# A change to a kernel

A Trainium2 kernel in raw Bass. Each change is traced through the code before it is run; then its result is given, and at the end why.

## The inputs

From the reference program:

~~~python
kernel_name = 'mk_cond_seq_d1_seqx_r2_a3c5b6'
~~~

The reference program's inputs, by name, type and shape:

~~~text
x: float32 [2, 2048, 576]
cond_1152: float32 [2, 576]
L0_cond_w_mod: float32 [576, 3456]
L0_cond_b_mod: float32 [3456]
L0_cond_w_qkv: float32 [576, 1728]
L0_cond_b_qkv: float32 [1728]
L0_cond_g_q: float32 [36]
L0_cond_g_k: float32 [36]
L0_cond_w_proj: float32 [576, 576]
L0_cond_b_proj: float32 [576]
L0_cond_w1: float32 [576, 2304]
L0_cond_b1: float32 [2304]
L0_cond_w2: float32 [2304, 576]
L0_cond_b2: float32 [576]
~~~

## The kernel

This version passes the check below. Parts that the changes do not touch are left out, as marked.

~~~python
import concourse.bass as bass
import numpy as np
from concourse import mybir
from collections import namedtuple
from contextlib import ExitStack
F32 = mybir.dt.float32
F16 = mybir.dt.float16
F32R = mybir.dt.float32r
BF16 = mybir.dt.bfloat16
I32 = mybir.dt.int32
ALU = mybir.AluOpType
ACT = mybir.ActivationFunctionType
AX = mybir.AxisListType
B, N, H = 2, 2048, 576
# ... lines 15 to 18 left out
P = 128
# ... lines 20 to 25 left out
NT = N // P
GH = 4
NG = NH // GH
# ... lines 29 to 33 left out
SP = 112
FT = MLP // P
PAIRS = FT // 2
# ... lines 37 to 40 left out
HALF = H // 2
BLOCK = FT * HALF
WS = 64.0
STEPS = NT // 2
UNITS = GH * NCH
LAG = 3
# ... lines 47 to 51 left out
LOW_AT = LAG + 1
# ... lines 53 to 60 left out
class Start:
# ... lines 62 to 64 left out
    def __init__(self, nc, ctx, keep, place, ps, wq, xhi, x, c, w_mod, b_mod, w_qkv, b_qkv, g_q, g_k, b2, gates_dram):
        sb = lambda n, s, d, at: place("st_" + n, s, d, at)
        sem = lambda n: ctx.enter_context(nc.semaphore("st_" + n))
# ... lines 68 to 78 left out
        self.cT, self.eT, self.rT = (sb(n, [P, KC, B], F32, 158080 + 64 * i) for i, n in enumerate(("cT", "eT", "rT")))
# ... lines 80 to 84 left out
        later = self.later = [sb(f"later{g}", [P, QK, N // 2], F32, at) for g, at in ((2, 127232), (3, 75520))]
        self.word = [[t[:, i, N // 4:N // 4 + self.COLS] for i in range(self.SLICED)] for t in later]
        self.word_hi = [t[:, QK - 1, N // 4:N // 4 + self.COLS // 2].bitcast(F16) for t in later]
# ... lines 88 to 129 left out
    def store_gates(self, sp):
        sp.wait_ge(self.gates_ready, 2)
        rows = self.gates_dram.rearrange("(b v n) -> b v n", b=B, v=3)
        for v, q, part in ((0, 0, 0), (1, 96, 0), (2, 96, 1)):
            for b in range(B):
                sp.dma_start(rows[b:b + 1, v, :], self.gate_rows[q + 16 * b:q + 16 * b + 1, part, :]).then_inc(self.gates_stored, 16)
# ... lines 136 to 145 left out
    def load_words(self, sp, n):
        g = self.AHEAD + n
        tail, bias = self.of_group(self.w_qkv[KF * P:H, :], g), self.of_group(bcast(self.b_qkv, 0, KT), g)
        part = lambda i, p0, p1: self.word[n][i][p0:p1, :].rearrange("p (t n) -> p t n", t=3)
        for k in range(KF):
            sp.dma_start(part(k, 0, P), self.of_group(self.w_qkv[k * P:(k + 1) * P, :], g)).then_inc(self.w_loaded, 16)
        for p0, i, src in ((0, KF, tail), (KT, KF, tail), (0, KC, tail), (KT, KC, bias)):
            sp.dma_start(part(i, p0, p0 + KT), src).then_inc(self.w_loaded, 16)
# ... lines 154 to 244 left out
    def lower(self, out, src, hi):
        return self.nc.vector.scalar_tensor_tensor(out=out, in0=src, scalar=WS, in1=hi, op0=ALU.mult, op1=ALU.subtract)
# ... lines 247 to 255 left out
    def slice_at(self, G, u, late=0):
# ... lines 257 to 303 left out
def attention_mlp(nc, keep, place, x, c, w_mod, b_mod, w_qkv, b_qkv, g_q, g_k, b2, sums_dram, den_dram, rden_dram, mods_dram, out, halves,
                  w_proj, b_proj, w1, b1, w2, gates_dram):
    with ExitStack() as ctx:
        sem = lambda n: ctx.enter_context(nc.semaphore("at_" + n))
        xf = x.rearrange("b n h -> (b n) h")
        GROUPS = B * NG
        TILES = (GROUPS - 1) * NT
# ... lines 311 to 319 left out
        sb = lambda n, s, d, at: place("at_" + n, s, d, at)
        wq = sb("wq", [P, 10, 3 * H], F16, 0)
        xhi = sb("xhi", [P, KC, N], F16, 34560)
        xlo = sb("xlo", [P, KC, N], F16, 55040)
        qk_even = sb("qk_even", [P, QK, N], F16, 75520)
        v32 = sb("v32", [P, 2 * NT, GH, RW], F32, 108288)
        qk_odd = sb("qk_odd", [P, QK, N], F16, 127232)
        stk = sb("stk", [P, 2, TPC, QK, P], F16, 127232)
# ... lines 328 to 336 left out
        v16 = sb("v16", [P, 2, 2 * SPLITS, RW], F16, 199232)
        oT = sb("oT", [VW, CH], F32, 201856)
        tstk = sb("tstk", [P, QK, P], F16, 203904)
# ... lines 340 to 344 left out
        diag = sb("diag", [P, P], F16, 209984)
# ... lines 346 to 352 left out
        ps = ctx.enter_context(nc.psum_tensor("at_ps", [P, 8, 512], F32))
# ... lines 354 to 366 left out
        scores_ready, exp_done, pv_done = sem("scores"), sem("exp"), sem("pv")
        oT_ready, oT_stored = sem("oT"), sem("oT_stored")
        rounded, low_p_ready, low_p_used = sem("rounded"), sem("low_p"), sem("low_p_used")
# ... lines 370 to 373 left out
        n_rows, n_hole, n_scaled, n_hat, n_hi, n_lo, n_turned = (
            sem("n_" + n) for n in ("rows", "hole", "scaled", "hat", "hi", "lo", "turned"))
# ... lines 376 to 378 left out
        slices = ([(w_proj[k * P:min((k + 1) * P, H), :], 2, [halves.wp[h, k * P:min((k + 1) * P, H), :].rearrange("p (a n) -> p a n", a=2) for h in range(2)])
                   for k in range(KC)] +
                  [(b_proj.unsqueeze(0), 2, [halves.wp[h, H:H + 1, :].rearrange("p (a n) -> p a n", a=2) for h in range(2)])] +
                  [(w1[k * P:min((k + 1) * P, H), f * P:(f + n) * P], n, w1_places(halves.w1, k, f, n)) for f, n in ((0, 5), (5, 4), (9, 5), (14, 4)) for k in range(KC)])
# ... lines 383 to 388 left out
        SPLIT_UNITS = (GROUPS - 1) * UNITS
        splits_before = lambda U: min(U, SPLIT_UNITS) * SPLITS
        ends = Ends(t_mm, t_yn, t_stored, scores_ready, pv_done, exp_done, oT_ready, oT_stored, low_p_used, splits_before(GROUPS * UNITS))
        start = Start(nc, ctx, keep, place, ps, wq, xhi, x, c, w_mod, b_mod, w_qkv, b_qkv, g_q, g_k, b2, gates_dram)
        rest = Mlp(nc, ctx, keep, place, ps, ends, x, sums_dram, den_dram, rden_dram, out, halves, b1, w2, gates_dram)
        hole, hole_later = [qkT[(HATS_IN + 1) % 2], qkT[HATS_IN % 2], qkT[HATS_IN % 2]], [start.later[HATS_IN % 2], start.later[1 - HATS_IN % 2], start.later[1 - HATS_IN % 2]]
        hat_hi, hat_lo = ([t[:, e, HOLE:N] for t in hole] for e in range(2))
        hat_rows = [[t[:, e:e + 2, at:at + HALF] for t, e, at in zip(hole_later, es, (HOLE // 2, c, HOLE // 2))] for es, c in (((2, 4, 2), 0), ((4, 4, 4), HALF))]
# ... lines 397 to 412 left out
        def _(sp):
# ... lines 414 to 447 left out
            def store_sums(G, u):
# ... lines 449 to 452 left out
                for part, p0 in ((0, 0), (1, HP)):
                    sp.dma_start(sums_dram[part, bass.ds(C, 1), bass.ds(h * HD, HD), :].rearrange("c d t -> (c d) t"),
                                 oT[p0:p0 + HD, :]).then_inc(oT_stored, 16)
                    sp.dma_start(den_dram[part, bass.ds(C, 1), bass.ds(h, 1), :].rearrange("c h t -> (c h) t"),
# ... lines 457 to 463 left out
            def store_slice(i):
                src, _, places = slices[i]
                for to, part in zip(places, word_of(i)[1:]):
                    sp.dma_start(to, part[0:src.shape[0]]).then_inc(w_stored, 16)
            def unit(G, u):
# ... lines 469 to 472 left out
                if G in HAT_GROUPS and u == 0:
                    sp.wait_ge(scores_ready, G * UNITS * STEPS)
                    both = start.later[G % 2][:, 2:6, HOLE // 2:HOLE // 2 + HALF]
                    sp.dma_start(both, bcast(mods_dram.rearrange("v (a n) -> (v a) n", a=2), 0, P)).then_inc(n_rows, 16)
                    load_hat(hat_in(G, 1)[1])
                if G == HATS_IN and u == LATE_FROM:
                    sp.wait_ge(scores_ready, (G * UNITS + UNITS // 2) * STEPS)
                    for i, row in enumerate((scale_row[1], shift_row[1])):
# ... lines 481 to 484 left out
                        sp.wait_ge(n_lo, NT + 1)
                    else:
                        sp.wait_ge(w_low, i)
                        store_slice(i - 1)
                    if i < SLICES:
                        src = slices[i][0]
                        sp.dma_start(xy[0:src.shape[0], 0:src.shape[1]], src).then_inc(w_loaded, 16)
                if G == 1 and u == 0:
                    sp.wait_ge(scores_ready, UNITS * STEPS)
                    sp.wait_ge(start.w_loaded, 16 * 8)
                    start.load_words(sp, 1)
                if G < GROUPS - 1:
                    sp.wait_ge(t_low, U + 2)
                    sp.wait_ge(t_high, 2 * U + 3)
                    if G in HAT_GROUPS and u == HOLE // P:
                        sp.wait_ge(n_turned, 32 * (HAT_FIRST[1] if G == HATS_IN else NT) + 32)
                    sp.dma_start_transpose(qkT[(G + 1) % 2][:, :, bass.ds(u * P, P)],
# ... lines 502 to 507 stand in the diff
                    load_row(2 * u - UNITS + 1)
                if G == GROUPS - 2 and u == rest.DEN_IN:
                    rest.load_den(sp, 0)
                if G == GROUPS - 2 and u == UNITS - 1:
                    rest.store_rden(sp, 0)
                if G == GROUPS - 1:
# ... lines 514 to 520 stand in the diff
                        load_hat(r + 1)
                    for part, whole in ((hat_hi, xhi), (hat_lo, xlo)):
                        sp.dma_start_transpose(whole[:, :, r * P:(r + 1) * P], part[hat_in(G, u)[2]]).then_inc(n_turned, 16)
            for G in range(GROUPS):
                for u in range(UNITS):
                    unit(G, u)
            store_sums(GROUPS - 1, UNITS - 1)
            sp.wait_ge(oT_stored, OS * (GROUPS * UNITS + OT))
            rest.sync(sp)
        @block.gpsimd
        def _(pool):
            def head(Hh):
                part, h, a = (Hh // GH) % 2, Hh % GH, Hh % 2
                if Hh == 0:
                    pool.wait_ge(raw_ready, RAWS)
                    pool.wait_ge(v_blank, 1)
                else:
                    pool.wait_ge(exp_done, (Hh * NCH - 1) * STEPS + 3)
                if Hh >= 2:
                    pool.wait_ge(low_p_used, (Hh - 1) * NCH * SPLITS)
                rows = v32[:, part * NT + 2 * SPLIT[0]:part * NT + 2 * SPLIT[-1] + 2, h, :]
# ... lines 542 to 599 left out
            for U in range(GROUPS * UNITS):
# ... lines 601 to 618 left out
                if G == GROUPS - 1:
                    rest.gpsimd_early(pool, u)
            rest.gpsimd(pool)
        @block.scalar
        def _(act):
# ... lines 624 to 634 left out
            def keep_sums(U):
                act.wait_ge(low_p_used, splits_before(U))
                act.wait_ge(pv_done, U * STEPS + 1)
# ... lines 638 to 653 left out
            def unit(G, u):
# ... lines 655 to 658 left out
                tail, fresh = G < GROUPS - 1, G < GROUPS - 2 or (G == GROUPS - 2 and not at_end)
                row = (G % 2) * NT if at_end else ((G + 1) % 2) * NT + u + 1
                for s in range(STEPS):
                    n = U * STEPS + s
                    act.wait_ge(scores_ready, n + 1)
                    V, t = divmod(n - NP, STEPS)
# ... lines 665 to 691 left out
                    if G == GROUPS - 1:
                        rest.scalar_early(act, u, s)
# ... lines 694 to 720 left out
            def high(m):
# ... lines 722 to 727 left out
                part, heads = stk[:, t % 2, i0:i1, :, :], xc[:, t % 2, i0:i1, :, :]
                act.copy(part[:, :, :, 1:1 + HD], heads).then_inc(high_ready, 1)
                act.copy(part[:, :, 0:GH, 1 + 2 * HD:SW], heads[:, :, 0:GH, :])
                act.copy(part[:, :, GH:QK, 1 + HD:1 + 2 * HD], heads[:, :, GH:QK, :]).then_inc(high_ready, 1)
# ... lines 732 to 790 left out
            for G in range(GROUPS):
                for u in range(UNITS):
                    unit(G, u)
            keep_sums(GROUPS * UNITS)
            rest.scalar(act)
        @block.vector
        def _(dve):
# ... lines 798 to 810 left out
            def tile_low(X):
                dve.wait_ge(t_high, 2 * X + 2)
                for e, at in ((0, 1 + HD), (GH, 1 + 2 * HD)):
                    last = nc.vector.tensor_tensor(tstk[:, e:e + GH, at:at + HD], txc[:, e:e + GH, :], tstk[:, e:e + GH, 1:1 + HD], ALU.subtract)
# ... lines 815 to 819 left out
            def round_p(U, s):
                n = split_number(U, s)
                dve.wait_ge(exp_done, U * STEPS + s + 3)
                if n >= NZ:
                    V, k = divmod(n - NZ, SPLITS)
                    dve.wait_ge(pv_done, V * STEPS + SPLIT[k] + 2)
                    dve.wait_ge(low_p_ready, n - NZ + 1)
                nc.vector.tensor_copy(pr[:, n % NZ, :], p[:, s % NP, :]).then_inc(rounded, 1)
            def low_p(U, s):
                n = split_number(U, s)
                dve.wait_ge(rounded, n + 1)
                if n >= NL:
                    dve.wait_ge(low_p_used, n - NL + 1)
                nc.vector.tensor_tensor(rest_of_p[:, n % NL, :], p[:, s % NP, :], pr[:, n % NZ, :].bitcast(F32), ALU.subtract).then_inc(low_p_ready, 1)
            def stats_row(G, u, s):
                half = UNITS // 2
                if G == STATS_IN and isinstance(u, int) and u >= half and s in (4, 5):
                    return 2 * (u - half)
                if isinstance(u, int) and s in (0, 1) and half < G * UNITS + u <= UNITS:
                    return 2 * (G * UNITS + u - half) - 1
# ... lines 840 to 854 left out
            def unit(G, u):
# ... lines 856 to 859 left out
                tail, fresh = G < GROUPS - 1, G < GROUPS - 2 or (G == GROUPS - 2 and not at_end)
                for s in range(STEPS):
                    n = U * STEPS + s
# ... lines 863 to 879 left out
                    if r is not None and s % 4 == 0:
                        dve.wait_ge(n_loaded, 16 * r + 16)
                        for h in range(2):
                            last = nc.vector.bn_stats(nstats[:, h, :], xy[:, h * HALF:(h + 1) * HALF])
# ... lines 884 to 901 left out
                    if G == GROUPS - 2 and isinstance(u, int) and u == rest.INVERT_IN and s == 2:
                        rest.invert_den(dve, 0)
                    if G == GROUPS - 1:
                        rest.vector_early(dve, u, s)
                        rest.vector_blocks(dve, u, s)
# ... lines 907 to 912 left out
            for n, (s_, credit) in enumerate(((exp_done, 2), (pv_done, 1), (oT_ready, OT), (oT_stored, OS * OT), (g_max, 1),
# ... lines 914 to 916 left out
            rest.credits()
            def stats_of(t):
# ... lines 919 to 923 left out
                for i in range(TPC):
                    for h in range(2):
                        last = nc.vector.bn_stats(stats[:, i, h, :], xin[:, (t % 2) * TPC + i, h * HALF:(h + 1) * HALF])
# ... lines 927 to 932 left out
            def normalise(t, tiles=range(TPC)):
# ... lines 934 to 936 left out
                for i in tiles:
                    for c0, c1, at in ((0, H, 0), (KF * P, H, H)):
                        last = nc.vector.tensor_scalar(y[:, i, at:at + c1 - c0], xin[:, (t % 2) * TPC + i, c0:c1], mv[:, i, 0:1],
# ... lines 940 to 963 left out
            def low(m):
                t, i0, i1 = PARTS[m][0:3]
                part = stk[:, t % 2, i0:i1, :, :]
                dve.wait_ge(high_ready, 2 * m + 1)
                for e, at in ((0, 1 + HD), (GH, 1 + 2 * HD)):
                    last = nc.vector.tensor_tensor(part[:, :, e:e + GH, at:at + HD], xc[:, t % 2, i0:i1, e:e + GH, :],
                                                   part[:, :, e:e + GH, 1:1 + HD], ALU.subtract)
# ... lines 971 to 1037 left out
            for G in range(GROUPS):
# ... lines 1039 to 1052 left out
            rest.vector(dve)
        @block.tensor
        def _(pe):
            def scores(G, U, h, qc, s):
                pe.wait_ge(exp_done, U * STEPS + s + 1)
# ... lines 1058 to 1064 left out
                last.then_inc(scores_ready, 1)
            def on_whole(U, s):
                V, t = divmod(U * STEPS + s - LAG, STEPS)
# ... lines 1068 to 1070 left out
            def sums(U, s):
                G, h = U // UNITS, U % UNITS // NCH
                pe.wait_ge(exp_done, U * STEPS + s + 3)
                for a in range(2):
                    last = nc.tensor.matmul(acc[a * HP:a * HP + RW, bank_of(U)], v32[:, (G % 2) * NT + 2 * s + a, h, :], p[:, s % NP, a * CH:(a + 1) * CH],
                                            start=(s == 0), stop=(s == STEPS - 1), skip_group_check=True)
# ... lines 1077 to 1086 left out
            def sums_low(U, s):
                Hh, k, n = U // NCH, SPLIT.index(s), split_number(U, s)
                pe.wait_ge(low_p_ready, n + 1)
                for a in range(2):
                    last = nc.tensor.matmul(acc[a * HP:a * HP + RW, bank_of(U)], v16[:, Hh % 2, 2 * k + a, :], rest_of_p[:, n % NL, a * CH:(a + 1) * CH],
                                            start=False, stop=(s == STEPS - 1), skip_group_check=True)
                last.then_inc(low_p_used, 1)
# ... lines 1094 to 1119 left out
            def product(t, i):
# ... lines 1121 to 1126 left out
                for n, (l, r) in enumerate(ops):
# ... lines 1128 to 1181 left out
            def attend(G, u):
                h, qc, U = u // NCH, u % NCH, G * UNITS + u
                at_end = u == UNITS - 1
                fresh = G < GROUPS - 2 or (G == GROUPS - 2 and not at_end)
                for s in range(STEPS):
# ... lines 1187 to 1197 left out
                    if s == LOW_AT and 0 < U <= SPLIT_UNITS:
                        for t in SPLIT:
                            sums_low(U - 1, t)
                    V, t = divmod(U * STEPS + s - LAG, STEPS)
# ... lines 1202 to 1207 left out
                    if G == GROUPS - 1:
                        rest.tensor_early(pe, u, s)
            for G in range(GROUPS):
                with pe.If(pe_unsafe > 0):
                    with pe.Fori(0, GH * NT) as n:
# ... lines 1213 to 1220 left out
                        pe.wait_ge(exp_done, G * UNITS * STEPS + 2)
# ... lines 1222 to 1233 left out
            for s in range(STEPS - LAG, STEPS):
                sums(GROUPS * UNITS - 1, s)
            rest.tensor(pe)
# ... lines 1237 to 1244 left out
def w1_places(w1, k, f, n):
    odd, at = divmod(f, FT // 2)
    of = lambda p0, p1, slot: w1[p0:p1, at:at + n, odd, slot, :]
    if k < KF:
        return of(0, P, k), of(0, P, KF + k)
    return tuple(of(side * KT, (side + 1) * KT, 2 * KF) for side in (odd, 1 - odd))
Halves = namedtuple("Halves", "wp w1 w2")
Ends = namedtuple("Ends", "t_mm t_yn t_stored scores_ready pv_done exp_done oT_ready oT_stored low_p_used all_splits")
class Mlp:
    UNITS_DONE = B * NG * UNITS
    TILES = (B * NG - 1) * NT
    CHUNKS = B * NCH
    DW = NH * N // P
    SLICES = KC + 1 + KC * 4
    DEN_IN, INVERT_IN = 12, 14
    MULTIPLY_IN, LOW_IN = ({u: k for k, u in enumerate(at)} for at in ((1, 3, 4, 5, 7), (2, 4, 5, 6, 8)))
    SUMS_AT = {2: 2, 4: 3, 5: 4}
    HIGH_IN = MULTIPLY_IN
    PROJECT_IN = {9 + i: i for i in range(TPC)}
    PROJECT_AT = (None, (0, 14), None, None, None, None, None, None)
# ... lines 1265 to 1271 stand in the diff
        sem = lambda n: ctx.enter_context(nc.semaphore("ml_" + n))
        self.nc, self.keep, self.ps, self.ends = nc, keep, ps, ends
        self.xf = x.rearrange("b n h -> (b n) h")
        self.outf = out.rearrange("b n h -> (b n) h")
        self.sums_dram, self.den_dram, self.rden_dram, self.gates_dram = sums_dram, den_dram, rden_dram, gates_dram
        self.halves, self.b1, self.w2 = halves, b1, w2
        self.wp = sb("wp", [P, 10, H], F16, 0)
        self.ring = sb("ring", [P, RING, BLOCK], F16, 11520)
        self.ohi = sb("ohi", [P, KC, CH], F16, 52992)
        self.olo = sb("olo", [P, KC, CH], F16, 58112)
        held = sb("held", [P, 2 * 3 * CH], F32, 63232)
        self.tok = held[:, 0:TPC * KC * P].rearrange("p (i n) -> p i n", i=TPC)
        self.slot = held[:, :].rearrange("p (s v n) -> p s v n", s=2, v=3)
        self.xhi = sb("xhi", [P, KC, CH], F16, 75520)
        self.xlo = sb("xlo", [P, KC, CH], F16, 80640)
        self.aff = sb("aff", [P, 2, CH], F32, 85760)
        self.gates = sb("gates", [P, B, 3, H], F32, 89856)
        self.part = sb("part", [P, 2, H], F32, 103680)
        self.x1 = sb("x1", [P, 2 * TPC, H], F32, 108288)
        self.hid = sb("hid", [P, 7, PAIRS, 2, CH // 2], F16, 126720)
        self.g32 = sb("g32", [P, 2, 2 * CH], F32, 191232)
# ... lines 1293 to 1302 stand in the diff
        self.b1col = sb("b1col", [P, FT], F32, 209408)
        self.held_loaded, self.x_loaded, self.stored = [sem("held_loaded0"), sem("held_loaded1")], sem("x_loaded"), sem("stored")
        self.den_loaded, self.rden_ready, self.rden_stored = sem("den_loaded"), sem("rden"), sem("rden_stored")
        self.added, self.den_added = sem("added"), sem("den_added")
        self.o_ready, self.ohi_ready, self.olo_ready = sem("o"), sem("ohi"), sem("olo")
        self.pair_ready, self.pair_taken, self.x1_ready = sem("pair"), sem("pair_taken"), sem("x1r")
        self.stats_ready, self.mv_ready, self.var_ready, self.rstd_ready, self.y_ready, self.x1b_ready = (
            sem("stats"), sem("mv"), sem("var"), sem("rstd"), sem("y"), sem("x1b"))
        self.xt_ready, self.aff_ready, self.xhi_ready, self.xlo_ready = (
            sem("xt"), sem("aff"), sem("xhi"), sem("xlo"))
        self.up_ready, self.gelu_done, self.mixed, self.hhi_ready, self.hlo_ready, self.out_ready = (
            sem("up"), sem("gelu"), sem("mixed"), sem("hhi"), sem("hlo"), sem("outr"))
        self.m_done, self.m_copied, self.down_step = sem("m_done"), sem("m_copied"), sem("down_step")
        self.ring_loaded = [sem(f"ring_loaded{n}") for n in range(RING)]
        self.w2_in_loaded, self.w2_step, self.w2_stored = (sem("w2_" + n) for n in ("in_loaded", "step", "stored"))
        self.gates_loaded, self.b1_loaded = sem("gates_loaded"), sem("b1_loaded")
        self.blank, self.wp_loaded = sem("blank"), sem("wp_loaded")
        self.first_stats, self.first_mv, self.first_var, self.first_rstd = sem("first_stats"), sem("first_mv"), sem("first_var"), sem("first_rstd")
# ... lines 1321 to 1331 left out
    def m_banks(self, idx):
        at = (0, 2, 4, 0, 2, 4, 2)[idx]
        return self.ps[:, at:at + 2, 0:HALF]
    def up_bank(self, f):
        return self.ps[:, (0, 1, 6, 7)[f % 4], :]
    def pair(self, r):
        return self.ps[:, 2 + 2 * (r % 2):4 + 2 * (r % 2), 0:HALF]
    @property
    def early_pair(self):
        return self.ps[:, 6:8, 0:HALF]
    def tr_bank(self, k):
        return self.ps[:, 6 + k % 2, :]
    def credits(self):
        for n, (s_, credit) in enumerate(((self.stored, 16), (self.gelu_done, 2), (self.xlo_ready, 1))):
            self.nc.vector.memset(self.keep.gate[:, 24 + n:25 + n], 0.0).then_inc(s_, credit)
    def load_sums(self, sp, J, ks):
        for k in ks:
            rows = P if k < KF else KT
            loaded = self.held_loaded[k % 2]
            if k >= 2:
                sp.wait_ge(self.olo_ready, J * KC + k - 1)
            for side in self.sides(k):
                for part in range(2):
                    sp.dma_start(self.slot[side:side + rows, k % 2, part, :],
                                 self.sums_dram[part, J:J + 1, k * P:k * P + rows, :].rearrange("c d t -> (c d) t")).then_inc(loaded, 16)
                for p0, p1, h, heads in head_rows(k):
                    den = self.rden_dram[J:J + 1, h:h + heads, :].rearrange("c h t -> (c h) t")
                    sp.dma_start(self.slot[side + p0:side + p1, k % 2, 2, :], bcast(den, 1, (p1 - p0) // heads)).then_inc(loaded, 16)
# ... lines 1360 to 1363 left out
    def load_wp(self, sp):
        wp, rows = self.wp, lambda half, r0, r1: self.halves.wp[half, r0:r1, :]
        for half in range(2):
            sp.dma_start(wp[:, half * KF:(half + 1) * KF, :], rows(half, 0, KF * P).rearrange("(k p) n -> p k n", p=P)).then_inc(self.wp_loaded, 16)
            sp.dma_start(wp[half * KT:(half + 1) * KT, 8, :], rows(half, KF * P, H)).then_inc(self.wp_loaded, 16)
        sp.wait_ge(self.blank, 1)
        sp.dma_start(wp[0:KT, 9, :], rows(0, KF * P, H)).then_inc(self.wp_loaded, 16)
        for half, row in ((0, 64), (1, 96)):
            sp.dma_start(wp[row:row + 1, 9, :], rows(half, H, H + 1)).then_inc(self.wp_loaded, 16)
    def load_block(self, sp, J, b):
        n = J * BLOCKS + b
        slot = n % RING
        if b >= RING:
            self.block_used(sp, J, b - RING)
        elif J:
            self.block_used(sp, J - 1, b + BLOCKS - RING)
        if b < W1_BLOCKS:
            width = min(FT - 4 * b, 4) * (2 * KF + 1) * P
            src = self.halves.w1.rearrange("p f a s n -> p (f a s n)")[:, b * 4 * (2 * KF + 1) * P:b * 4 * (2 * KF + 1) * P + width]
        else:
            width, src = BLOCK, self.halves.w2[B_OF[b - W1_BLOCKS]].rearrange("p j h n -> p (j h n)")
        sp.dma_start(self.ring[:, slot, 0:width], src).then_inc(self.ring_loaded[slot], 16)
    def block_used(self, sp, J, b):
        if b < W1_BLOCKS:
            sp.wait_ge(self.up_ready, J * FT + min(4 * b + 4, FT))
        else:
            sp.wait_ge(self.m_done, J * 7 + b - W1_BLOCKS + 1)
    def block(self, pe, J, b):
        n = J * BLOCKS + b
# ... lines 1393 to 1431 stand in the diff
            sp.dma_start(self.den[b][:, part * self.DW:(part + 1) * self.DW], self.den_half(self.den_dram[part], b)).then_inc(self.den_loaded, 16)
    def store_rden(self, sp, b):
        sp.wait_ge(self.rden_ready, b + 1)
        sp.dma_start(self.den_half(self.rden_dram, b), self.den[b][:, self.DW:2 * self.DW]).then_inc(self.rden_stored, 16)
    def sync_early(self, sp, u):
        ends = self.ends
        if u == 0:
            sp.wait_ge(ends.t_mm, self.TILES)
            sp.wait_ge(ends.t_stored, 16 * self.TILES + 16)
            sp.wait_ge(ends.scores_ready, (self.UNITS_DONE - UNITS) * STEPS)
            sp.wait_ge(self.rden_stored, 16)
            self.load_sums(sp, 0, (0, 1))
            self.load_wp(sp)
        if u == 1:
            sp.wait_ge(ends.pv_done, (self.UNITS_DONE - UNITS) * STEPS + 1)
            self.load_x(sp, 0)
            sp.dma_start(self.gates[:, :, :, :].rearrange("p b v n -> p (b v n)"), bcast(self.gates_dram, 0, P)).then_inc(self.gates_loaded, 16)
            with self.nc.allow_non_contiguous_dma(reason="a short vector"):
                for odd in range(2):
                    sp.dma_start(self.b1col.rearrange("p (f a) -> p f a", a=2)[:, :, odd],
                                 self.b1[odd * PAIRS * P:(odd + 1) * PAIRS * P].rearrange("(f p) -> p f", p=P)).then_inc(self.b1_loaded, 16)
        if u in self.SUMS_AT:
            self.load_sums(sp, 0, (self.SUMS_AT[u],))
        if u == 8:
            for b in range(RING):
                self.load_block(sp, 0, b)
        if u == UNITS - 1:
            sp.wait_ge(self.xt_ready, KC)
            self.load_sums(sp, 1, (0, 1))
    def sync(self, sp):
        quarter = lambda J, a, h: (self.outf[J * CH + a * CH // 2:J * CH + (a + 1) * CH // 2, h * HALF:(h + 1) * HALF].rearrange("(i p) n -> p i n", p=P),
                                   self.x1[:, (J % 2) * TPC + 2 * a:(J % 2) * TPC + 2 * a + 2, h * HALF:(h + 1) * HALF])
        def store(J):
            sp.wait_ge(self.out_ready, 4 * (J + 1))
            sp.dma_start(self.outf[J * CH:(J + 1) * CH, :].rearrange("(i p) n -> p i n", p=P),
                         self.x1[:, (J % 2) * TPC:(J % 2 + 1) * TPC, :]).then_inc(self.stored, 16)
        sp.wait_ge(self.ends.pv_done, self.UNITS_DONE * STEPS + 1)
        sp.wait_ge(self.w2_stored, 32 * PAIRS)
        self.load_den(sp, 1)
        for J in range(self.CHUNKS):
            more = J + 1 < self.CHUNKS
# ... lines 1473 to 1486 stand in the diff
            for b in range(6, BLOCKS):
                self.load_block(sp, J, b)
            if more:
                self.load_block(sp, J + 1, 0)
                if J + 2 < self.CHUNKS:
                    sp.wait_ge(self.xt_ready, (J + 2) * KC)
                    self.load_sums(sp, J + 2, (0, 1))
                for b in range(1, RING):
                    self.load_block(sp, J + 1, b)
        last = self.CHUNKS - 1
        for n, (a, h) in enumerate(((1, 0), (0, 1), (1, 1), (0, 0))):
            sp.wait_ge(self.out_ready, 4 * last + n + 1)
            sp.dma_start(*quarter(last, a, h)).then_inc(self.stored, 16)
        sp.wait_ge(self.stored, 16 * (self.CHUNKS + 4))
    def gpsimd_early(self, pool, u):
        if u == self.TURN_IN:
            for k in range(KC):
# ... lines 1504 to 1510 left out
    def gpsimd(self, pool):
        pool.wait_ge(self.gates_loaded, 16)
        for J in range(self.CHUNKS):
# ... lines 1514 to 1518 left out
            if J == 0:
                pool.wait_ge(self.ends.pv_done, self.UNITS_DONE * STEPS + 1)
# ... lines 1521 to 1525 left out
    def high_o(self, act, J, k):
        act.wait_ge(self.o_ready, J * KC + k + 1)
        act.copy(self.ohi[:, k, :], self.total(k)).then_inc(self.ohi_ready, 1)
# ... lines 1529 to 1540 left out
    def scalar_early(self, act, u, s):
        if u in self.HIGH_IN and s == 7:
            self.high_o(act, 0, self.HIGH_IN[u])
        if u == self.TURN_IN and s in self.AFFINE_AT:
            self.affine(act, 0, self.AFFINE_AT[s])
    def scalar(self, act):
        def gelu(J, f):
            m, n = J * FT + f, J * PAIRS + f // 2
# ... lines 1549 to 1551 left out
            act.activation(self.g32[:, n % 2, (f % 2) * CH:(f % 2 + 1) * CH], self.up_bank(f), ACT.Gelu_apprx_tanh, bias=self.b1col[:, f:f + 1],
                           scale=1.0 / WS).then_inc(self.gelu_done, 1)
        def high(J, j):
            n = J * PAIRS + j
            act.wait_ge(self.gelu_done, 2 * n + 2 + 2)
            act.copy(self.hid[:, 5:7, j, 0, :], self.quarters(n)[:, 0:4:3, :]).then_inc(self.hhi_ready, 1)
            act.wait_ge(self.mixed, 3 * n + 1)
            act.copy(self.hid[:, 0:2, j, 0, :], self.mix[:, 0:2, :]).then_inc(self.hhi_ready, 1)
            act.wait_ge(self.mixed, 3 * n + 3)
            act.copy(self.hid[:, 2:5, j, 0, :], self.mix[:, 2:5, :]).then_inc(self.hhi_ready, 1)
        def take(J, idx, out, rows, quarters):
            if rows:
                act.wait_ge(self.x1_ready, rows)
            if quarters:
                act.wait_ge(self.out_ready, quarters)
            act.wait_ge(self.m_done, 7 * J + idx + 1)
            act.copy(out, self.m_banks(idx)).then_inc(self.m_copied, 1)
        act.wait_ge(self.b1_loaded, 32)
# ... lines 1570 to 1575 stand in the diff
                high(J, j)
                if more and j in self.ADD_AT:
                    self.high_o(act, J + 1, self.ADD_AT[j])
            take(J, 0, self.part[:, 1, :].rearrange("p (i n) -> p i n", i=2), TPC * (J + 2) if more else TPC * (J + 1), 4 * J)
            take(J, 1, self.corner[:, :, :], 0, 4 * J)
            if more:
                for k in self.TURN_WITH[2]:
                    self.affine(act, J + 1, k)
            take(J, 3, self.corner[:, :, :], 0, 4 * J + 1)
            if more:
                for k in self.TURN_WITH[3] + self.TURN_WITH[4]:
                    self.affine(act, J + 1, k)
    def add_o(self, dve, J, k):
        dve.wait_ge(self.held_loaded[k % 2], 16 * (self.per_chunk[k % 2] * J + self.so_far[k]))
        self.nc.vector.tensor_tensor(self.total(k), self.total(k), self.slot[:, k % 2, 1, :], ALU.add).then_inc(self.added, 1)
    def multiply_o(self, dve, J, k):
        dve.wait_ge(self.added, J * KC + k + 1)
        self.nc.vector.tensor_tensor(self.total(k), self.total(k), self.slot[:, k % 2, 2, :], ALU.mult).then_inc(self.o_ready, 1)
    def low_o(self, dve, J, k):
        rows = P if k < KF else KT
        dve.wait_ge(self.ohi_ready, J * KC + k + 1)
        self.nc.vector.tensor_tensor(self.olo[0:rows, k, :], self.total(k)[0:rows, :], self.ohi[0:rows, k, :], ALU.subtract).then_inc(self.olo_ready, 1)
# ... lines 1598 to 1602 left out
    def vector_early(self, dve, u, s):
        if u == 0 and s == 2:
            dve.wait_ge(self.ends.t_mm, self.TILES)
            self.nc.vector.memset(self.wp[64:P, 9, :], 0.0).then_inc(self.blank, 1)
            self.nc.vector.memset(self.olo[64:P, KF, :], 1.0)
        if u in self.MULTIPLY_IN and s == 3:
            self.add_o(dve, 0, self.MULTIPLY_IN[u])
        if u in self.MULTIPLY_IN and s == 5:
            self.multiply_o(dve, 0, self.MULTIPLY_IN[u])
        if u in self.LOW_IN and s == 1:
            self.low_o(dve, 0, self.LOW_IN[u])
# ... lines 1614 to 1619 left out
        if u in self.NORMAL_IN:
# ... lines 1621 to 1623 left out
            if s == 1:
                dve.wait_ge(self.x1_ready, i + 1)
                for h in range(2):
                    last = self.nc.vector.bn_stats(self.stats[:, i, h, :], self.x1[:, i, h * HALF:(h + 1) * HALF])
# ... lines 1628 to 1631 left out
            if s == 5:
                dve.wait_ge(self.first_rstd, i + 1)
                row = self.x1[:, i, :]
                for c0, c1, at in ((0, H, 0), (KF * P, H, H)):
                    last = self.nc.vector.tensor_scalar(self.tok[:, i, at:at + c1 - c0], row[:, c0:c1], self.mv[:, i, 0:1],
# ... lines 1637 to 1643 left out
    def gate_part(self, dve, i, r, pair, b, v):
        dve.wait_ge(self.pair_ready, r + 1)
        gate = self.gates[:, b, v, :].rearrange("p (h n) -> p h n", h=2)
        self.nc.vector.tensor_tensor(self.part[:, i % 2, :].rearrange("p (h n) -> p h n", h=2), pair, gate, ALU.mult).then_inc(self.pair_taken, 1)
    def add_part(self, dve, J, i, r, after):
        row = self.x1[:, (J % 2) * TPC + i, :]
        dve.wait_ge(self.pair_taken, r + 1)
        self.nc.vector.tensor_tensor(row, row, self.part[:, i % 2, :], ALU.add).then_inc(after, 1)
# ... lines 1652 to 1654 left out
    def vector(self, dve):
# ... lines 1656 to 1659 left out
        def project(J, r0):
# ... lines 1661 to 1666 left out
            for i in range(TPC):
                for h in range(2):
                    last = nc.vector.bn_stats(self.stats[:, i, h, :], row(i)[:, h * HALF:(h + 1) * HALF])
# ... lines 1670 to 1676 left out
            for i in range(TPC):
                for c0, c1, at in ((0, H, 0), (KF * P, H, H)):
                    last = nc.vector.tensor_scalar(self.tok[:, i, at:at + c1 - c0], row(i)[:, c0:c1], self.mv[:, i, 0:1],
                                                   self.rstd[:, 1, i:i + 1], ALU.subtract, ALU.mult)
            last.then_inc(self.y_ready, 1)
        def hidden(J, j):
            n = J * PAIRS + j
            q, mix, hid = self.quarters(n), self.mix, self.hid
# ... lines 1685 to 1687 left out
            nc.vector.tensor_tensor(mix[:, 0:2, :], q[:, 0:2, :], bcast(q[:, 3, :], 1, 2), ALU.add).then_inc(self.mixed, 1)
            nc.vector.tensor_tensor(mix[:, 2:4, :], q[:, 1:3, :], q[:, 0:4:3, :], ALU.subtract).then_inc(self.mixed, 1)
            nc.vector.tensor_tensor(mix[:, 4, :], q[:, 0, :], q[:, 2, :], ALU.add).then_inc(self.mixed, 1)
# ... lines 1691 to 1693 left out
            nc.vector.tensor_tensor(hid[:, 0:2, j, 1, :], mix[:, 0:2, :], hid[:, 0:2, j, 0, :], ALU.subtract).then_inc(self.hlo_ready, 1)
            dve.wait_ge(self.hhi_ready, 3 * n + 3)
            nc.vector.tensor_tensor(hid[:, 2:5, j, 1, :], mix[:, 2:5, :], hid[:, 2:5, j, 0, :], ALU.subtract).then_inc(self.hlo_ready, 1)
        def down(J, turn):
            u, v = (self.part[:, n, :].rearrange("p (i n) -> p i n", i=2) for n in range(2))
# ... lines 1699 to 1702 left out
            def finish(of, n, a, h):
                cols = slice(h * HALF, (h + 1) * HALF)
# ... lines 1705 to 1722 left out
            dve.wait_ge(self.m_done, done + 4)
            dve.wait_ge(self.m_copied, 3 * J + 3)
            dve.wait_ge(self.down_step, step + 1)
            fold(u, u, M(3), ALU.add)
            low_x(3)
            dve.wait_ge(self.m_done, done + 5)
            fold(v, v, M(4), ALU.subtract)
            fold(c, c, M(4), ALU.add)
            finish(c, 8, 0, 1)
            low_x(4)
            dve.wait_ge(self.m_done, done + 6)
            fold(u, u, M(5), ALU.add)
            finish(u, 10, 1, 1)
            dve.wait_ge(self.m_done, done + 7)
            fold(v, v, M(6), ALU.add)
            finish(v, 12, 0, 0)
        dve.wait_ge(self.ends.oT_stored, OS * (self.UNITS_DONE + OT))
# ... lines 1740 to 1754 stand in the diff
    def turn_y(self, pe, J, ks):
        pe.wait_ge(self.y_ready, J + 1)
        for k in ks:
            if k >= 2 or J:
                pe.wait_ge(self.aff_ready, J * KC + k - 1 if k >= 2 else J * KC)
            for i in range(TPC):
                last = self.nc.tensor.transpose(self.tr_bank(k)[:, i * P:(i + 1) * P], self.tok[:, i, k * P:(k + 1) * P], self.keep.ident[:, :])
            last.then_inc(self.xt_ready, 1)
    def tensor_early(self, pe, u, s):
        if u in self.PROJECT_IN and self.PROJECT_AT[s]:
            i, (n0, n1) = self.PROJECT_IN[u], self.PROJECT_AT[s]
            ops = list(split_products(self.ohi, self.olo, self.wp, slice(i * P, (i + 1) * P), slice(0, H)))
            if n0 == 0:
                if i == 0:
                    pe.wait_ge(self.olo_ready, KC)
                    pe.wait_ge(self.wp_loaded, 16 * 7)
                    pe.wait_ge(self.ends.t_yn, self.TILES + 1)
                else:
                    pe.wait_ge(self.pair_taken, i)
            for n in range(n0, n1):
                l, w = ops[n]
                for half in range(2):
                    last = self.nc.tensor.matmul(self.early_pair[:, half, :], l, w[:, half * HALF:(half + 1) * HALF],
# ... lines 1778 to 1784 left out
    def tensor(self, pe):
        nc, keep, ends = self.nc, self.keep, self.ends
        def by_token(i, r, ops):
# ... lines 1788 to 1790 left out
            for n, (l, w) in enumerate(ops):
                for half in range(2):
                    last = nc.tensor.matmul(self.pair(i)[:, half, :], l, w[:, half * HALF:(half + 1) * HALF],
                                            start=(n == 0), stop=(n == len(ops) - 1))
            last.then_inc(self.pair_ready, 1)
        def project(J, r0):
# ... lines 1797 to 1799 left out
            for i in range(TPC):
                if J == 1 and i == 1:
                    pe.wait_ge(ends.oT_ready, self.UNITS_DONE + OT)
                by_token(i, r0 + i, split_products(self.ohi, self.olo, self.wp, slice(i * P, (i + 1) * P), slice(0, H)))
        def up(J):
# ... lines 1805 to 1813 left out
            def whole(f, first):
                ops = list(split_products(self.xhi, self.xlo, w1(f), slice(0, CH), slice(None), bias=False))[:-1]
                for n, (xs, w) in enumerate(ops):
# ... lines 1817 to 1819 left out
            if J == 0:
                pe.wait_ge(ends.exp_done, self.UNITS_DONE * STEPS + 2)
# ... lines 1822 to 1836 left out
        def down(J, turn):
            for idx in range(7):
                w = self.block(pe, J, W1_BLOCKS + idx).rearrange("p (j h n) -> p j h n", j=PAIRS, h=2)
# ... lines 1840 to 1849 left out
                for j in range(PAIRS):
                    if idx == 0:
                        pe.wait_ge(self.hlo_ready, 3 * (J * PAIRS + j + 1))
                    h = self.hid[:, A_OF[idx], j, :, :]
                    for i in range(2):
                        t = slice(i * P, (i + 1) * P)
                        for n, (a, b) in enumerate(((0, 0), (0, 1), (1, 0))):
                            last = nc.tensor.matmul(self.m_banks(idx)[:, i, :], h[:, a, t], w[:, j, b, :],
                                                    start=(j == 0 and n == 0), stop=(j == PAIRS - 1 and n == 2))
# ... lines 1859 to 1861 left out
        for J in range(self.CHUNKS):
            more = J + 1 < self.CHUNKS
            up(J)
            if more:
                project(J + 1, TPC + TPC * J)
            down(J, more)
class Keep:
    def __init__(self, ctx, nc):
        sb = lambda n, s, d: ctx.enter_context(nc.sbuf_tensor(n, s, d))
        self.ident = sb("ident", [P, P], F32)
        self.ident16 = sb("ident16", [P, P], F16)
# ... lines 1873 to 1876 left out
        self.ones16 = sb("ones16", [P, 1], F16)
# ... lines 1878 to 1880 left out
def dit_block(nc, x, c, w_mod, b_mod, w_qkv, b_qkv, g_q, g_k, w_proj, b_proj, w1, b1, w2, b2, out, o_dram, gates_dram):
    sums_dram = nc.dram_tensor("head_sums", (2, B * NCH, H, CH), F32, kind="Internal").ap()
    den_dram = nc.dram_tensor("head_den", (2, B * NCH, NH, CH), F32, kind="Internal").ap()
    rden_dram = nc.dram_tensor("head_rden", (B * NCH, NH, CH), F32, kind="Internal").ap()
    mods_dram = nc.dram_tensor("mod_rows", (2, H), F32, kind="Internal").ap()
    halves = Halves(nc.dram_tensor("w_proj_halves", (2, H + 1, H), F16, kind="Internal").ap(),
                    nc.dram_tensor("w1_halves", (P, FT // 2, 2, 2 * KF + 1, P), F16, kind="Internal").ap(),
                    nc.dram_tensor("w2_halves", (7, P, FT // 2, 2, HALF), F16, kind="Internal").ap())
    with ExitStack() as ctx:
        keep = Keep(ctx, nc)
        def place(name, shape, dtype, at):
            with ExitStack() as one:
                if at:
                    one.enter_context(nc.sbuf_tensor(name + "_below", [P, at // 4], F32))
                return one.enter_context(nc.sbuf_tensor(name, shape, dtype))
        attention_mlp(nc, keep, place, x, c, w_mod, b_mod, w_qkv, b_qkv, g_q, g_k, b2, sums_dram, den_dram, rden_dram, mods_dram, out, halves,
                      w_proj, b_proj, w1, b1, w2, gates_dram)
_INS = ["x", "cond_1152"] + ["L0_cond_" + n for n in
        ("w_mod", "b_mod", "w_qkv", "b_qkv", "g_q", "g_k", "w_proj", "b_proj", "w1", "b1", "w2", "b2")]
def kernel(**inputs):
# ... lines 1901 to 1911 left out
    gates_dram = nc.dram_tensor("gates_row", (B * 3 * H,), F32, kind="Internal").ap()
    dit_block(nc, *args, out, o_dram, gates_dram)
    return _run(nc, [arrays], core_ids=[0]).results[0]["out_0"]
~~~

## The check

Each version is built for the chip and then run in the instruction-level simulator with its race detector on. The run must end, and the outputs must be finite and agree with the reference within bounds. A version can fail by a data race, a semaphore race, a deadlock, NaN or inf, wrong values, a read of memory that it has not written, or a refusal by the build. The simulator fills memory that was never written with NaN and refuses most reads of bytes that still belong to an earlier tile.

## Change 1, to the kernel above

~~~diff
--- before.py
+++ after.py
@@ -502,6 +502,8 @@
                                            tstk[:, :, :].rearrange("p e n -> p (e n)")).then_inc(t_stored, 16)
                 if U == 0:
                     start.load_words(sp, 0)
+                if G == GROUPS - 1:
+                    rest.sync_blocks(sp, u)
                 if U:
                     store_sums((U - 1) // UNITS, (U - 1) % UNITS)
                 if G == STATS_IN and u >= UNITS // 2:
@@ -514,7 +516,6 @@
                     if u == 0:
                         sp.wait_ge(w_stored, 32 * SLICES + 32)
                     rest.sync_early(sp, u)
-                    rest.sync_blocks(sp, u)
                 if r is not None:
                     sp.wait_ge(n_lo, r + 2)
                     if r + 1 not in (HAT_FIRST[2], NT):
@@ -1265,7 +1266,7 @@
     NORMAL_IN = {10 + i: i for i in range(TPC)}
     TURN_IN = 14
     TURN_AT, AFFINE_AT, LOW_X_AT = ({s: k for k, s in enumerate(at)} for at in ((0, 1, 3, 4, 6), (1, 2, 4, 5, 7), (2, 3, 5, 6)))
-    ADD_AT, LOW_AT = ({j: k for k, j in enumerate(at)} for at in ((0, 2, 4, 5, 7), (1, 3, 5, 6, 8)))
+    ADD_AT, LOW_AT = {1: 2, 2: 3, 4: 4}, {0: 1, 2: 2, 3: 3, 5: 4}
     TURN_WITH = {2: (0, 1), 3: (2, 3), 4: (4,)}
     def __init__(self, nc, ctx, keep, place, ps, ends, x, sums_dram, den_dram, rden_dram, out, halves, b1, w2, gates_dram):
         sb = lambda n, s, d, at: place("ml_" + n, s, d, at)
@@ -1293,10 +1294,9 @@
         self.mix = sb("mix", [P, 5, CH // 2], F32, 199424)
         self.corner = sb("corner", [P, 2, HALF], F32, 204544)
         self.den = [sb(f"den{b}", [P, 2 * self.DW], F32, 207104) for b in range(B)]
-        self.w2_in = sb("w2_in", [P, 2, 4, HALF], F32, 176384)
-        self.w2_mix = sb("w2_mix", [P, 5, HALF], F32, 185600)
-        self.w2_hi = sb("w2_hi", [P, 7, HALF], F16, 191360)
-        self.w2_lo = sb("w2_lo", [P, 7, HALF], F16, 195392)
+        self.w2_in = sb("w2_in", [P, 2, 4, HALF], F32, 75520)
+        self.w2_mix = sb("w2_mix", [P, 5, HALF], F32, 176384)
+        self.w2_parts = sb("w2_parts", [P, 2, 2, 7, HALF], F16, 182144)
         self.stats = sb("stats", [P, TPC, 2, 6], F32, 209152)
         self.mv = sb("mv", [P, TPC, 2], F32, 209344)
         self.rstd = sb("rstd", [P, 2, TPC], F32, 209376)
@@ -1393,39 +1393,44 @@
         pe.wait_ge(self.ring_loaded[n % RING], 16 * (n // RING + 1))
         return self.ring[:, n % RING, :]
     def sync_blocks(self, sp, u):
-        if 1 <= u <= PAIRS:
-            sp.wait_ge(self.w2_step, 4 * u)
-            for half, part in enumerate((self.w2_hi, self.w2_lo)):
-                sp.dma_start(self.halves.w2[:, :, u - 1, half, :].rearrange("m p n -> p m n"), part[:, :, :]).then_inc(self.w2_stored, 16)
         if u < PAIRS:
             if u == 0:
-                sp.wait_ge(self.ends.low_p_used, self.ends.all_splits)
-            if u >= 2:
-                sp.wait_ge(self.w2_step, 4 * u - 4)
+                sp.wait_ge(self.ends.scores_ready, (self.UNITS_DONE - UNITS) * STEPS)
+            else:
+                sp.wait_ge(self.w2_step, 4 * u - 3)
             for k in range(2):
                 f = u + k * PAIRS
                 sp.dma_start(self.w2_in[:, u % 2, 2 * k:2 * k + 2, :].rearrange("p a n -> p (a n)"), self.w2[f * P:(f + 1) * P, :]).then_inc(self.w2_in_loaded, 16)
+        j = u - 2
+        if 0 <= j < PAIRS:
+            sp.wait_ge(self.w2_step, min(4 * j + 6, 4 * PAIRS))
+            for half in range(2):
+                sp.dma_start(self.halves.w2[:, :, j, half, :].rearrange("m p n -> p m n"), self.w2_parts[:, j % 2, half, :, :]).then_inc(self.w2_stored, 16)
     def vector_blocks(self, dve, u, s):
         if not 1 <= u <= PAIRS:
             return
         nc, j = self.nc, u - 1
-        w, mix, hi, lo = self.w2_in[:, j % 2, :, :], self.w2_mix, self.w2_hi, self.w2_lo
+        w, mix = self.w2_in[:, j % 2, :, :], self.w2_mix
+        hi, lo = self.w2_parts[:, j % 2, 0, :, :], self.w2_parts[:, j % 2, 1, :, :]
         if s == 0:
             dve.wait_ge(self.w2_in_loaded, 32 * j + 32)
             if j == 0:
                 dve.wait_ge(self.ends.low_p_used, self.ends.all_splits)
+            else:
+                dve.wait_ge(self.w2_step, 4 * j)
             nc.vector.tensor_tensor(mix[:, 0:2, :], w[:, 0:2, :], w[:, 2:4, :], ALU.subtract)
             nc.vector.tensor_tensor(mix[:, 2:4, :], bcast(w[:, 0, :], 1, 2), w[:, 1:4:2, :], ALU.add)
             nc.vector.tensor_tensor(mix[:, 4, :], w[:, 2, :], w[:, 3, :], ALU.add).then_inc(self.w2_step, 1)
         if s == 2:
-            if j:
-                dve.wait_ge(self.w2_stored, 32 * j)
+            if j >= 2:
+                dve.wait_ge(self.w2_stored, 32 * j - 32)
             dve.wait_ge(self.w2_step, 4 * j + 1)
             nc.vector.tensor_scalar(hi[:, 0:5, :], mix[:, :, :], WS, None, ALU.mult)
             nc.vector.tensor_scalar(hi[:, 5:7, :], w[:, 0:4:3, :], WS, None, ALU.mult).then_inc(self.w2_step, 1)
         if s == 4:
             dve.wait_ge(self.w2_step, 4 * j + 2)
             nc.vector.scalar_tensor_tensor(out=lo[:, 0:5, :], in0=mix[:, :, :], scalar=WS, in1=hi[:, 0:5, :], op0=ALU.mult, op1=ALU.subtract).then_inc(self.w2_step, 1)
+        if s == 6:
             nc.vector.scalar_tensor_tensor(out=lo[:, 5:7, :], in0=w[:, 0:4:3, :], scalar=WS, in1=hi[:, 5:7, :], op0=ALU.mult, op1=ALU.subtract).then_inc(self.w2_step, 1)
     def load_den(self, sp, b):
         for part in range(2):
@@ -1473,14 +1478,12 @@
             if J:
                 store(J - 1)
             if more:
+                self.load_sums(sp, J + 1, (2, 3))
                 self.load_x(sp, J + 1)
-                self.load_sums(sp, J + 1, (2,))
             self.load_block(sp, J, 4)
             if more:
-                self.load_sums(sp, J + 1, (3,))
+                self.load_sums(sp, J + 1, (4,))
             self.load_block(sp, J, 5)
-            if more:
-                self.load_sums(sp, J + 1, (4,))
             if J == 0:
                 self.store_rden(sp, 1)
                 sp.wait_ge(self.rden_stored, 16 * B)
@@ -1570,6 +1573,9 @@
         act.wait_ge(self.w2_stored, 32 * PAIRS)
         for J in range(self.CHUNKS):
             more = J + 1 < self.CHUNKS
+            if more:
+                self.high_o(act, J + 1, 0)
+                self.high_o(act, J + 1, 1)
             for j in range(PAIRS):
                 gelu(J, 2 * j)
                 gelu(J, 2 * j + 1)
@@ -1740,15 +1746,20 @@
         dve.wait_ge(self.w2_stored, 32 * PAIRS)
         for J in range(self.CHUNKS):
             more = J + 1 < self.CHUNKS
+            if more:
+                for k in range(2):
+                    self.add_o(dve, J + 1, k)
+                    self.multiply_o(dve, J + 1, k)
+                self.low_o(dve, J + 1, 0)
             for j in range(PAIRS):
                 hidden(J, j)
                 if J == 0 and j == PAIRS // 2:
                     self.invert_den(dve, 1)
+                if more and j in self.LOW_AT:
+                    self.low_o(dve, J + 1, self.LOW_AT[j])
                 if more and j in self.ADD_AT:
                     self.add_o(dve, J + 1, self.ADD_AT[j])
                     self.multiply_o(dve, J + 1, self.ADD_AT[j])
-                if more and j in self.LOW_AT:
-                    self.low_o(dve, J + 1, self.LOW_AT[j])
             if more:
                 project(J + 1, TPC + TPC * J)
             down(J, more)
~~~

### Trace

1. The diff, hunk by hunk.
 a. `rest.sync_blocks(sp, u)` moves ahead of `store_sums` and of the `w_stored` wait in the last group.
 b. `ADD_AT, LOW_AT` lose k=0 and k=1 additions, and their j change.
 c. `w2_in` moves to byte 75520; `w2_mix` to 176384; `w2_hi`/`w2_lo` become `w2_parts` at 182144, two slots.
 d. `sync_blocks`/`vector_blocks` get new counts on `w2_step` and `w2_stored`.
 e. `sync` loads sums (2,3), then x, then block 4, sums 4, block 5.
 f. ACT does `high_o(J+1, 0)` and `(J+1, 1)` before the pair loop.
 g. DVE does add/multiply for k=0,1 and `low_o` k=0 before the loop; inside it, low comes before add.

2. Sizes. `ring` from 11520 to `ohi` 52992 with 10368-byte blocks gives RING 4. `v32` spans 18944 bytes, so RW is 37, which suggests HD 36, 16 heads and 8 groups; the last group is 7 (odd), STEPS 8, UNITS 16, PAIRS 9. `w2_in` takes 2·4·288·4 = 9216, so 75520 to 84736. `w2_mix` takes 5760, to 182144. `w2_parts` takes 2·2·7·288·2 = 16128, to 198272. The old set ended at 199424, so no new bytes are taken up there, and `p` below 176384 is untouched.

3. Is 75520 free when the first load lands? It is inside `qk_even` (75520 to 108288). Group 7 uses `qk_odd`; group 6 is the last reader of `qk_even`. The load waits `scores_ready >= (UNITS_DONE - UNITS) * STEPS`, which covers every group 6 score. The transposes of group 6 write `qkT[(G + 1) % 2]`, the odd one. Closed by that wait.

4. Do `ml_xhi` (75520 to 80640) and `xlo` (80640 to 85760) collide with it? `affine` runs at TURN_IN 14, and block 8 is read for the last time at u=9, s=6. The turn follows `y_ready`, which DVE raises after its normalising units 10 to 13. The vector queue is strict FIFO by the Trainium skill's PSUM page, and y comes later through its own semaphores. `aff` starts at 85760, past 84736.

5. Load counts. u=0 fills slot 0 and raises `w2_in_loaded` to 32. At u=1 the load waits `w2_step >= 1`, raised at DVE unit 1, s=0, after that engine waited 32. At u=5 it waits 17: block 4, s=0, itself behind `w2_step >= 16`, so block 3's last read of slot 1 is done. At u=8 it waits 29. DVE's wait `32*j+32` can be met only by loads 0..j, since load j+1 needs block j's own first step. No alternate increment meets it.

6. Parts counts. Block j writes slot j%2 after `w2_stored >= 32*j-32`, i.e. blocks 0..j-2 stored. The store of j-1 waits `w2_step >= 4j+2`, raised only after that DVE write, so it cannot fill the count. Store 0 at u=2 waits 6; store 7 at u=9 waits 34; store 8 at u=10 waits min(38, 36) = 36, and 36 is what nine blocks of four steps give. Total stored is 288 = `32 * PAIRS`, which ACT, DVE and SP wait for later.

7. Same-engine hazards on DVE. The Trainium skill's Vector page warns that back-to-back reads after writes need a semaphore. s=2 waits 4j+1 (mix), s=4 waits 4j+2 (hi). s=6 reads hi[5:7] and w, already covered by 4j+2. The next s=0 waits 4j before it rewrites mix. Closed.

8. Can SP now deadlock, waiting before `store_sums`? At unit u it waits for DVE's s=2 of the same unit u at most. `keep_sums(U)` copies unit U-1 and needs the earlier store of U-2, which SP issues in its unit U-1. DVE's s=2 of block j needs stores up to u-3, issued at unit u-1. `low_o` at u=2, s=1 needs `ohi` from ACT at u=1. Sums k=2 is loaded at u=2 after that, and used at u=4. No cycle in the printed lines.

9. Does the earlier call lose an order? Formerly block 0's load followed `sp.wait_ge(w_stored, 32 * SLICES + 32)`, so all DVE writes above 176384 followed the slice stores. Now block 0's mix and slot 0 (176384 to 190208) follow only `low_p_used` and `scores_ready`. Slot 1 (190208 up) still follows it, since load 1 comes after `sync_early(0)`'s neighbour wait. Whether the slice words lie below 190208 rests on left-out placements; `pr` and `rest_of_p`, covered by `low_p_used`, are natural occupants there. This stays the one open point.

10. Main loop, J=0. `load_sums(1, (0, 1))` was issued at u=15 after `xt_ready >= KC`. DVE adds and multiplies k=0, 1; ACT rounds both; DVE lowers 0 (`olo_ready` 6). SP loads k=2 on 6. At j=0 DVE lowers 1 (7), SP loads k=3. j=1 adds 2; j=2 lowers 2 (8) and adds 3; SP loads k=4 on 8 after block 4. j=3 lowers 3, j=4 adds 4, j=5 lowers 4. Each slot k%2 is reloaded after its low pass. ACT's `high_o` at j=1, 2, 4 matches the adds.

11. Is any wait circular? hidden(0..2) needs f up to 5, blocks 0 and 1, already loaded before SP's stalls. Blocks 4 and 5 follow later and f=16 is the first to need block 4. For J=3, the sums of chunk 4 come from SP's iteration 2 after `xt_ready` for chunk 3; `rden` of batch 1 is stored at J=0. At J=7 `more` is false and nothing is awaited.

12. `ohi` is rewritten earlier: does PE still read it? ACT waits `o_ready`, behind `held_loaded`, behind SP's `xt_ready`, which PE raises after that chunk's projection matmuls; the Trainium skill says matmuls complete in program order. `tok` is written in `project` after `low_o` 4. Both close.

13. Weighing. All counts agree and no deadlock appears. The riskiest new access is the load into `qk_even` bytes, closed by the `scores_ready` wait; the remaining doubt is the lost `w_stored` order of step 9, which would be a data race only if the slice words sit under mix or slot 0. A pass is forecast.

Verdict before the run: it passes the check (chance of passing: 73 in 100).

### Result

The version passed the check. It also gave the right result on a Trainium2 chip.

## Why change 1 passed

A near version failed with a semaphore race:

~~~text
SemaphoreRace: DVE (I-15123) waits for semaphore $246 ml_w2_stored >= 32, which can be met by SP (I-1439) (incremented it to 16), SP (I-1440) (incremented it to 32) and also by SP (I-1440) (incremented it to 32), SP (I-1457) (incremented it to 48): on hardware the wait may pass after either.
~~~

From that version to this one:

~~~diff
--- before.py
+++ after.py
@@ -1404,5 +1404,5 @@
         j = u - 2
         if 0 <= j < PAIRS:
-            sp.wait_ge(self.w2_step, 4 * j + 4)
+            sp.wait_ge(self.w2_step, min(4 * j + 6, 4 * PAIRS))
             for half in range(2):
                 sp.dma_start(self.halves.w2[:, :, j, half, :].rearrange("m p n -> p m n"), self.w2_parts[:, j % 2, half, :, :]).then_inc(self.w2_stored, 16)
~~~

The fragile place is the two-slot reuse of `w2_parts`. Block j's `s == 2` step overwrites slot j%2 after `dve.wait_ge(self.w2_stored, 32 * j - 32)`, a count meant for the stores of blocks 0 to j-2. Each block's two DMAs add 32, so block 2 waits for 32.

`sp.wait_ge(self.w2_step, min(4 * j + 6, 4 * PAIRS))` keeps that count unambiguous. The store of block 1 needs 10, and DVE raises the tenth step only in block 2's `s == 2` work, after its wait for 32 has passed. Nothing from block 1 can then help to fill 32.

The near version waited `4 * j + 4`. Store 1 then needed only 8, reached at the end of block 1, before DVE's wait. The message shows 32 met by I-1439 and I-1440, or with I-1457 taking part; likely I-1457 is block 1's first store. The deciding rule is in the message, and the Trainium skill's DMA page agrees: with two DMAs in flight on one semaphore, a wait can pass before the earlier one has fully landed. In that case slot 0 could be rewritten while still being stored; a chip run of the near version is not run.

The trace in hindsight. Step 6 decided it: the store of j-1 waits for `4j+2`, which DVE raises only after its own wait, "so it cannot fill the count". That is exactly what the near version lacked. Its numbers recount: 6, 34, 36, and 288 in all. Step 9 rested on left-out placements of the slice words; the clean run settles that doubt for the simulator's race detector, and the chip result was right. Step 3 named the protecting wait for scores but did not take up the hole placements in `qkT`.

To carry over. When a buffer gains a second slot and its stores share one completion semaphore, check that each later store is held until the waiter for the earlier count has passed, or until the stores which that count means have completed, not merely until its own data is ready.
